# A change to a kernel

A Trainium2 kernel in raw Bass. Each change is traced through the code before it is run; then its result is given, and at the end why.

## The reference

~~~python
import numpy as np
import jax
import jax.numpy as jnp
def _softmax(x, axis=-1):
    return jax.nn.softmax(x, axis=axis)
def _gelu(x):
    return jax.nn.gelu(x, approximate=True)
def _silu(x):
    return jax.nn.silu(x)
def _sigmoid(x):
    return jax.nn.sigmoid(x)
def _layernorm(x, axis=-1, eps=1e-05):
    m = jnp.mean(x, axis=axis, keepdims=True)
    v = jnp.var(x, axis=axis, keepdims=True)
    return (x - m) / jnp.sqrt(v + eps)
def _scatter_add(tgt, idx, src, axis=0):
    return tgt.at[idx].add(src)
def _segment_sum(src, seg, n):
    return jax.ops.segment_sum(src, seg, n)
kernel_name = 'mk_adj_resnorm_d1_adj_r2_bf0363'
def setup_inputs(seed: int=0):
    np.random.seed(seed)
    _w = jnp.asarray
    def _rec_inputs():
        import jax
        import jax.numpy as jnp
        _gk = jax.random.key(seed)
        x = -0.000929 + 1 * jax.random.normal(jax.random.fold_in(_gk, 1), (8192, 128), jnp.float32)
        _a = jax.random.bernoulli(jax.random.fold_in(_gk, 2), 0.000244141, (8192, 8192))
        adj = _a.astype(jnp.int32)
        return (x, adj)
    x, adj = _rec_inputs()
    def _L0_gnn_setup():
        import jax, jax.numpy as jnp
        import numpy as np
        N = 4096
        D_IN = 128
        D_OUT = 128
        ALPHA = 0.2
        NEG = -9000000000000000.0
        key = jax.random.key(seed)
        k1, k2, k3, k4 = jax.random.split(key, 4)
        input = jax.random.normal(k1, (N, D_IN), dtype=jnp.float32)
        adj = jax.random.randint(k2, (N, N), 0, 2, dtype=jnp.int32)
        lim_w = 1.414 * np.sqrt(6.0 / (D_IN + D_OUT))
        W = jax.random.uniform(k3, (D_IN, D_OUT), jnp.float32, -lim_w, lim_w)
        lim_a = 1.414 * np.sqrt(6.0 / (2 * D_OUT + 1))
        a = jax.random.uniform(k4, (2 * D_OUT, 1), jnp.float32, -lim_a, lim_a)
        return {'input': input, 'adj': adj, 'W': W, 'a': a}
    _L0_gnn_all = _L0_gnn_setup()
    _L0_gnn_in = {k: v for k, v in _L0_gnn_all.items() if k in ('W', 'a')}
    del _L0_gnn_all
    return {'x': x, 'adj': adj, 'L0_gnn_W': _L0_gnn_in['W'], 'L0_gnn_a': _L0_gnn_in['a']}
def reference(x, adj, L0_gnn_W, L0_gnn_a):
    import jax
    import jax.numpy as jnp
    def _L0_gnn_ref(input, adj, W, a):
        import jax, jax.numpy as jnp
        import numpy as np
        N = 4096
        D_IN = 128
        D_OUT = 128
        ALPHA = 0.2
        NEG = -9000000000000000.0
        h = input @ W
        a1 = a[:D_OUT, 0]
        a2 = a[D_OUT:, 0]
        e = (h @ a1)[:, None] + (h @ a2)[None, :]
        e = jnp.where(e > 0, e, ALPHA * e)
        e = jnp.where(adj > 0, e, NEG)
        attention = jax.nn.softmax(e, axis=1)
        h_prime = attention @ h
        return jax.nn.elu(h_prime)
    x = _layernorm(x + _L0_gnn_ref(x, adj, L0_gnn_W, L0_gnn_a), axis=-1)
    return x
_drawn_inputs = setup_inputs
def setup_inputs(seed=0):
    import zlib
    import numpy as np
    out = dict(_drawn_inputs(seed))
    spreads = {}
    factors = {}
    for name, (base, spread) in spreads.items():
        noise = np.random.default_rng([zlib.crc32(name.encode()), seed]).standard_normal(out[name].shape)
        drawn = base * np.exp(spread * noise) if base else spread * noise
        out[name] = jnp.asarray(drawn.astype(out[name].dtype))
    for name, factor in factors.items():
        out[name] = (out[name] * factor).astype(out[name].dtype)
    return out
~~~

## The kernel

This version passes the check below. Parts that the changes do not touch are left out, as marked.

~~~python
from contextlib import ExitStack
import concourse.bass as bass
from concourse import mybir
SLOTS = 10
CHUNKS = 3
NEG = -9000000000000000.0
ALPHA = 0.2
EPS = 1e-5
class Steps:
    def __init__(self, eng, sem):
        self.eng, self.sem, self.n = eng, sem, 0
    def after(self, instruction):
        self.n += 1
        instruction.then_inc(self.sem, 1)
        self.eng.wait_ge(self.sem, self.n)
def hold(eng, sem, value, spare):
    eng.wait_ge(sem, value)
    eng.sem_inc(spare, 1)
def graph_attention(nc, x, adj, W, a, out):
    fp32, i32, u32, bf16 = mybir.dt.float32, mybir.dt.int32, mybir.dt.uint32, mybir.dt.bfloat16
    ACT, ALU, AX = mybir.ActivationFunctionType, mybir.AluOpType, mybir.AxisListType
    N, D = x.shape
    P = 128
    assert D == P and adj.shape[0] == N and adj.shape[1] == N
    TILES = N // P
    EDGES = CHUNKS * P
    HALF = N // 2
    BITS = 8
    FOLD = HALF // BITS
    assert FOLD == 512
    PAIR = 2
    GROUPS = 2
    BODY = PAIR * GROUPS
    BODIES = TILES // BODY
    HALVES = 2 * BODY
    LOAD_SLOTS = 4
    SQUARES = 4
    CAND = 2 * 8 * BITS
    PC = PAIR * CHUNKS
    ROW_COL, START_COL = SLOTS, SLOTS + 1
    SENT = SLOTS + 2
    adj_tiles = adj.rearrange("(t p) c -> t p c", p=P)
    out_tiles = out.rearrange("(t p) c -> p t c", p=P)
    x_tiles = x.rearrange("(t p) c -> p t c", p=P)
    with ExitStack() as stack:
        sb = lambda name, shape, dt: stack.enter_context(nc.sbuf_tensor(name, shape, dt))
        ps = lambda name, shape, dt: stack.enter_context(nc.psum_tensor(name, shape, dt))
        sem = lambda name: stack.enter_context(nc.semaphore(name))
# ... lines 49 to 52 left out
        bit_ident = sb("bit_ident", [P, BITS, P], bf16)
        bit_mask = sb("bit_mask", [P, BITS], i32)
        code_base = sb("code_base", [P, PAIR, 2, 8, BITS], i32)
        row_id = sb("row_id", [P, TILES], i32)
        offset = sb("offset", [P, P], i32)
        before = sb("before", [P, P], fp32)
        edge_iota = sb("edge_iota", [P, EDGES], i32)
        edge_id = sb("edge_id", [P, PC], i32)
        row_iota = sb("row_iota", [P, P], i32)
        slot_iota = sb("slot_iota", [P, SLOTS], i32)
        ones = sb("ones", [P, P], fp32)
        W_sb = sb("W_sb", [P, D], fp32)
        WT_sb = sb("WT_sb", [P, D], fp32)
        a_sb = sb("a_sb", [P, 2], fp32)
        a_bc = sb("a_bc", [P, 2, P], fp32)
# ... lines 68 to 90 left out
        middle = sb("middle", [P, PAIR], fp32)
        from_middle = sb("from_middle", [P, PAIR, EDGES], fp32)
        over = sb("over", [P, PAIR], fp32)
        bad = sb("bad", [P, TILES], fp32)
        cap = sb("cap", [P, GROUPS, PAIR, SLOTS], fp32)
        empty = sb("empty", [P, GROUPS, PAIR], fp32)
        sent = sb("sent", [P, PAIR, SENT], fp32)
        row_edge = sb("row_edge", [P, GROUPS, PAIR, EDGES], fp32)
        edge_in = sb("edge_in", [P, PC, SENT], fp32)
        slot_of = sb("slot_of", [P, PC], fp32)
        at_slot = sb("at_slot", [P, GROUPS, PC, SLOTS], fp32)
        own_code = sb("own_code", [P, PC, SLOTS], fp32)
        edge_code = sb("edge_code", [P, PC], fp32)
        index = sb("index", [P, GROUPS, PC], u32)
        edge_row = sb("edge_row", [P, GROUPS, PC, P], fp32)
        nb = sb("nb", [P, GROUPS + 1, PC, D], fp32)
        dot = sb("dot", [P, PC, D], fp32)
        t_edge = sb("t_edge", [P, PC], fp32)
        t_slot = sb("t_slot", [P, PC, SLOTS], fp32)
        score = sb("score", [P, PAIR, SLOTS], fp32)
        score_l = sb("score_l", [P, PAIR, SLOTS], fp32)
        score_e = sb("score_e", [P, PAIR, SLOTS], fp32)
        weight = sb("weight", [P, PAIR, SLOTS], fp32)
        share = sb("share", [P, PAIR, SLOTS], fp32)
        row_max = sb("row_max", [P, PAIR], fp32)
        w_sum = sb("w_sum", [P, PAIR], fp32)
        w_inv = sb("w_inv", [P, PAIR], fp32)
        own_share = sb("own_share", [P, PC, SLOTS], fp32)
        edge_w = sb("edge_w", [P, PC], fp32)
        spread = sb("spread", [P, PC, P], fp32)
        x_att = sb("x_att", [P, PAIR, P], fp32)
        empty_diag = sb("empty_diag", [P, PAIR, P], fp32)
        z_one = sb("z_one", [P, PAIR, D], fp32)
        z_exp = sb("z_exp", [P, PAIR, D], fp32)
        elu = sb("elu", [P, PAIR, D], fp32)
        y = sb("y", [P, PAIR, D], fp32)
# ... lines 127 to 168 left out
        fold = ps("fold", [P, LOAD_SLOTS, FOLD], fp32)
        small = ps("small", [P, 512], fp32)
        x_att_ps = ps("x_att_ps", [P, PAIR, 256], fp32)
        h_ps = ps("h_ps", [P, PAIR, 256], fp32)
        misc = ps("misc", [P, 512], fp32)
        starts_ps = misc[:, 160:160 + PAIR]
        edge_in_ps = small[:, 64:64 + PC * SENT].rearrange("p (c k) -> p c k", k=SENT)
        t_row_ps = misc[:, 192:192 + PAIR * SLOTS].rearrange("p (t k) -> p t k", k=SLOTS)
        share_ps = small[:, 256:256 + PC * SLOTS].rearrange("p (c k) -> p c k", k=SLOTS)
        x_loaded = [sem(f"x_loaded{q}") for q in range(4)]
        weights_loaded = sem("weights_loaded")
        loaded = [sem(f"loaded{s}") for s in range(LOAD_SLOTS)]
        gathered = [sem(f"gathered{g}") for g in range(GROUPS)]
        out_stored = [sem(f"out_stored{g}") for g in range(GROUPS)]
        iotas_ready = sem("iotas_ready")
        v_const = sem("v_const")
        consts_ready = sem("consts_ready")
# ... lines 186 to 216 left out
        spread_ready = sem("spread_ready")
# ... lines 218 to 236 left out
        def stage(i, g, k):
            j, place = i - (k - g + 1) // GROUPS, (g - k) % GROUPS
            return None if isinstance(j, int) and not 0 <= j < BODIES else (j, place)
        def steps(eng, step):
            for n in range(3 * GROUPS):
                step(n // GROUPS, n % GROUPS)
            with eng.Fori(3, BODIES - 1) as i:
                for g in range(GROUPS):
                    step(i, g)
            for g in range(GROUPS - 1):
                step(BODIES - 1, g)
        final = (BODIES - 1, GROUPS - 1)
        back1, back2, back3, back4 = (stage(*final, k) for k in range(1, 5))
        is_final = lambda j, g: isinstance(j, int) and (j, g) == final
        nb_of = lambda j, g: nb[:, GROUPS if is_final(j, g) else g, :, :]
        first = lambda j: isinstance(j, int) and j == 0
        count = lambda j, g: j * GROUPS + (g + 1)
        def edges_to_rows(eng, j, g):
            for c in range(PC):
                last_one = eng.tensor_scalar(edge_row[:, g, c, :], row_iota[:],
                                             edge_in[:, c, ROW_COL:ROW_COL + 1], None, ALU.is_equal)
            last_one.then_inc(edge_row_made, 1)
        with nc.Block() as block:
            @block.sync
            def _(sp):
                nc.sync.dma_start(W_sb[:], W).then_inc(weights_loaded, 16)
                with nc.allow_non_contiguous_dma(reason="256 numbers, one per partition"):
                    nc.sync.dma_start(a_sb[:, 0:1], a[D:2 * D, :]).then_inc(weights_loaded, 16)
                    nc.sync.dma_start(a_sb[:, 1:2], a[0:D, :]).then_inc(weights_loaded, 16)
                Q = TILES // 4
# ... lines 267 to 269 left out
                def step(i, g):
                    for h in range(g * 2 * PAIR, (g + 1) * 2 * PAIR):
                        if not (first(i) and h < LOAD_SLOTS):
                            sp.wait_ge(squared, i * HALVES + (h + 1 - LOAD_SLOTS))
                        tile = adj_tiles[bass.ds(i * BODY + h // 2, 1), :, (h % 2) * HALF:(h % 2 + 1) * HALF]
                        nc.sync.dma_start(adj_sb[:, h % LOAD_SLOTS, :], tile.rearrange("o p c -> (o p) c")
                                          ).then_inc(loaded[h % LOAD_SLOTS], 16)
# ... lines 277 to 282 left out
                with sp.If(n > 0):
                    with sp.Fori(0, n) as r:
# ... lines 285 to 291 left out
                        hold(sp, row_stored, (r + 1) * 16, sp_spare)
            @block.gpsimd
            def _(pool):
                nc.gpsimd.iota(offset[:], pattern=[[1, P]], base=0, channel_multiplier=-1).then_inc(iotas_ready, 1)
                nc.gpsimd.iota(code_base[:].rearrange("p t h s b -> p (t h) s b"),
                               pattern=[[0, PAIR], [-HALF, 2], [0, 8], [-FOLD, BITS]], base=N,
                               channel_multiplier=0).then_inc(iotas_ready, 1)
                nc.gpsimd.iota(row_id[:], pattern=[[P, TILES]], base=1, channel_multiplier=1).then_inc(iotas_ready, 1)
                nc.gpsimd.iota(edge_iota[:], pattern=[[1, EDGES]], base=0, channel_multiplier=0).then_inc(iotas_ready, 1)
                nc.gpsimd.iota(edge_id[:].rearrange("p (t c) -> p t c", c=CHUNKS), pattern=[[0, PAIR], [P, CHUNKS]],
                               base=0, channel_multiplier=1).then_inc(iotas_ready, 1)
                nc.gpsimd.iota(row_iota[:], pattern=[[1, P]], base=1, channel_multiplier=0).then_inc(iotas_ready, 1)
                nc.gpsimd.iota(slot_iota[:], pattern=[[1, SLOTS]], base=0, channel_multiplier=0).then_inc(iotas_ready, 1)
                pool.wait_ge(consts_ready, 1)
                def spread_weights(j, g):
                    hold(pool, edge_w_ready, count(j, g), pool_spare)
                    nc.gpsimd.tensor_tensor(spread[:], edge_row[:, g, :, :],
                                            edge_w[:].unsqueeze(2).to_broadcast([P, PC, P]),
                                            ALU.mult).then_inc(spread_ready, 1)
                def norm_factors(j, g):
                    hold(pool, stats_ready, count(j, g), pool_spare)
                    if not (first(j) and g == 0):
                        hold(pool, scaled, count(j, g) - 1, pool_spare)
                    pool.sem_clear(p_step)
                    v = Steps(pool, p_step)
                    v.after(nc.gpsimd.tensor_tensor(var_eps[:], mean_var[:, :, 1], eps_all[:], ALU.add))
                    v.after(nc.gpsimd.tensor_tensor(rstd[:], var_eps[:], minus_half[:], ALU.pow))
                    v.after(nc.gpsimd.tensor_tensor(scaled_mean[:], mean_var[:, :, 0], rstd[:], ALU.mult))
                    nc.gpsimd.tensor_tensor(shift[:], scaled_mean[:], minus_one[:], ALU.mult
                                            ).then_inc(norm_ready, 1)
                def gather(j, g):
                        hold(pool, indexed, count(j, g), pool_spare)
                        if not first(j) and not is_final(j, g):
                            hold(pool, summed, count(j, g) - GROUPS, pool_spare)
                        for c in range(PC):
                            nc.gpsimd.indirect_dma_start(
                                out=nb_of(j, g)[:, c, :], out_offset=None, in_=x[:, :],
                                in_offset=bass.IndirectOffsetOnAxis(ap=index[:, g, c:c + 1], axis=0),
                                bounds_check=N - 1, oob_is_err=False).then_inc(gathered[g], 16)
                def step(i, g):
                    p1, p2, p3 = (stage(i, g, k) for k in (1, 2, 3))
                    if p1:
                        hold(pool, edge_in_ready, count(*p1), pool_spare)
                        edges_to_rows(nc.gpsimd, *p1)
                        gather(*p1)
                    if p3:
                        norm_factors(*p3)
                    if p2:
                        spread_weights(*p2)
# ... lines 341 to 351 left out
            def _(act):
                act.wait_ge(w_turned, 1)
                nc.scalar.copy(WT_sb[:], misc[:, 0:P]).then_inc(wt_ready, 1)
                def square_half(i, g, q):
                    h = g * 2 * PAIR + q
                    act.wait_ge(loaded[h % LOAD_SLOTS], i * (16 * HALVES // LOAD_SLOTS)
                                + 16 * (h // LOAD_SLOTS + 1))
                    if not (first(i) and h < SQUARES):
                        act.wait_ge(folded, i * HALVES + (h + 1 - SQUARES))
                    if first(i) and h == SQUARES - 1:
                        act.wait_ge(s_ready, 1)
                    if q == 0 and not first(i):
                        act.wait_ge(listed, count(i, g) - GROUPS)
                    nc.scalar.activation(square[:, h % SQUARES, :], adj_sb[:, h % LOAD_SLOTS, :], ACT.Square,
                                         accum_out=half_sum[:, h:h + 1]).then_inc(squared, 1)
                def exp_weights(j, g):
                    act.wait_ge(scored, count(j, g))
                    nc.scalar.activation(weight[:], score_e[:], ACT.Exp).then_inc(weighed, 1)
                def exp_elu(j, g):
                    act.wait_ge(h_made, count(j, g))
                    nc.scalar.activation(z_exp[:], h_ps[:, :, 0:D], ACT.Exp).then_inc(elu_exp, 1)
                def distances(j, g):
                    act.wait_ge(middle_ready, count(j, g))
                    for t in range(PAIR):
                        last = nc.scalar.activation(from_middle[:, t, :], edge_iota[:], ACT.Abs,
                                                    bias=middle[:, t:t + 1])
                    last.then_inc(from_middle_made, 1)
                def copy_sums(j, g):
                    act.wait_ge(summed, count(j, g))
                    nc.scalar.copy(x_att[:], x_att_ps[:, :, 0:P]).then_inc(x_att_ready, 1)
                def scale(j, g):
                    act.wait_ge(norm_ready, count(j, g))
                    if not first(j):
                        act.wait_ge(out_stored[g], j * 16)
                    for t in range(PAIR):
                        last = nc.scalar.activation(y_out[:, g, t, :], y[:, t, :], ACT.Identity,
                                                    bias=shift[:, t:t + 1], scale=rstd[:, t:t + 1])
                    last.then_inc(scaled, 1)
                def store(j, g):
                    act.wait_ge(scaled, count(j, g))
                    nc.scalar.dma_start(out_tiles[:, bass.ds(j * BODY + g * PAIR, PAIR), :],
                                        y_out[:, g, :, :]).then_inc(out_stored[g], 16)
# ... lines 394 to 446 left out
            def _(pe):
                pe.wait_ge(weights_loaded, 48)
                pe.wait_ge(consts_ready, 1)
                nc.tensor.transpose(misc[:, 0:P], W_sb[:], ident[:]).then_inc(w_turned, 1)
                pe.wait_ge(wt_ready, 1)
                for k in range(2):
# ... lines 453 to 461 left out
                pe.wait_ge(x_mean_ready, 1)
                nc.tensor.transpose(misc[:, 0:P], x_mean_bc[:], ident[:]).then_inc(x_mean_turned, 1)
                def fold_half(i, g, q):
                    h = g * 2 * PAIR + q
                    pe.wait_ge(squared, i * HALVES + (h + 1))
                    if not (first(i) and h < LOAD_SLOTS):
                        pe.wait_ge(picked, i * HALVES + (h + 1 - LOAD_SLOTS))
                    for b in range(BITS):
                        last = nc.tensor.matmul(fold[:, h % LOAD_SLOTS, :], bit_ident[:, b, :],
                                                square[:, h % SQUARES, b * FOLD:(b + 1) * FOLD],
                                                start=b == 0, stop=b == BITS - 1)
                    last.then_inc(folded, 1)
                def chunk_of(g, c):
                    return row_edge[:, g, c // CHUNKS, (c % CHUNKS) * P:(c % CHUNKS + 1) * P]
                def count_starts(j, g):
                    pe.wait_ge(listed, count(j, g))
                    nc.tensor.matmul(starts_ps, before[:], found[:], start=True, stop=True).then_inc(starts_made, 1)
                def fill_edges(j, g):
                    pe.wait_ge(routed, count(j, g))
                    for c in range(PC):
                        last = nc.tensor.matmul(edge_in_ps[:, c, :], chunk_of(g, c), sent[:, c // CHUNKS, :],
                                                start=True, stop=True)
                    last.then_inc(edges_filled, 1)
                def send_scores(j, g):
                    pe.wait_ge(edge_row_made, count(j, g))
                    pe.wait_ge(t_ready, count(j, g))
                    for t in range(PAIR):
                        for c in range(CHUNKS):
                            last = nc.tensor.matmul(t_row_ps[:, t, :], edge_row[:, g, t * CHUNKS + c, :],
                                                    t_slot[:, t * CHUNKS + c, :],
                                                    start=c == 0, stop=c == CHUNKS - 1)
                    last.then_inc(t_sent, 1)
                def send_shares(j, g):
                    pe.wait_ge(shared, count(j, g))
                    for c in range(PC):
                        last = nc.tensor.matmul(share_ps[:, c, :], chunk_of(g, c), share[:, c // CHUNKS, :],
                                                start=True, stop=True)
                    last.then_inc(share_sent, 1)
                def sum_neighbours(j, g):
                    pe.wait_ge(spread_ready, count(j, g))
                    for t in range(PAIR):
                        for c in range(CHUNKS):
                            nc.tensor.matmul(x_att_ps[:, t, 0:P], nb_of(j, g)[:, t * CHUNKS + c, :],
                                             spread[:, t * CHUNKS + c, :], start=c == 0, stop=False)
                        last = nc.tensor.matmul(x_att_ps[:, t, 0:P], x_mean_bc[:], empty_diag[:, t, :],
                                                start=False, stop=True)
                    last.then_inc(summed, 1)
                def times_W(j, g):
                    pe.wait_ge(x_att_ready, count(j, g))
                    for t in range(PAIR):
                        last = nc.tensor.matmul(h_ps[:, t, 0:D], x_att[:, t, :], W_sb[:], start=True, stop=True)
                    last.then_inc(h_made, 1)
                def step(i, g):
# ... lines 515 to 531 left out
                def keep_warm(products):
                    for _ in range(products):
                        nc.tensor.matmul(fold[:, 0, :], bit_ident[:, 0, :], square[:, 0, 0:FOLD],
                                         start=True, stop=True)
# ... lines 536 to 570 left out
                with pe.If(n > 0):
                    with pe.Fori(0, n) as r:
                        hold(pe, row_to_pe, r * 6 + 1, pe_spare)
                        nc.tensor.transpose(misc[0:1, 0:P], key_max[:], ident[:]).then_inc(pe_to_row, 1)
                        hold(pe, row_picked, r + 1, pe_spare)
                        nc.tensor.matmul(misc[:, P:P + 1], ones[0:1, :], this_key[:], start=True, stop=True
# ... lines 577 to 583 left out
                        hold(pe, row_to_pe, r * 6 + 4, pe_spare)
                        nc.tensor.transpose(misc[0:1, 0:P], r_max[:], ident[:]).then_inc(pe_to_row, 1)
                        hold(pe, row_to_pe, r * 6 + 5, pe_spare)
                        nc.tensor.matmul(misc[:, P:P + 1], ones[0:1, :], r_negmax[:], start=True, stop=True
# ... lines 588 to 599 left out
            def _(dve):
                s = Steps(dve, v_const)
                nc.vector.memset(nb[:], 0.0)
                nc.vector.memset(ones[:], 1.0)
                nc.vector.memset(minus_half[:], -0.5)
                nc.vector.memset(minus_one[:], -1.0)
                nc.vector.memset(eps_all[:], EPS)
                for b in range(BITS):
                    nc.vector.memset(bit_mask[:, b:b + 1], 1 << b)
                dve.wait_ge(iotas_ready, 7)
                s.after(nc.vector.tensor_scalar(ident[:], offset[:], 0.0, None, ALU.is_equal))
                for b in range(BITS):
                    last = nc.vector.tensor_scalar(bit_ident[:, b, :], ident[:], float(1 << b), None, ALU.mult)
                s.after(last)
                dve.wait_ge(weights_loaded, 48)
                nc.vector.tensor_scalar(before[:], offset[:], 0.0, None, ALU.is_gt)
                nc.vector.tensor_copy(sent[:, :, ROW_COL], row_id[:, 0:1].to_broadcast([P, PAIR]))
                for k in range(2):
                    last = nc.vector.tensor_scalar(a_bc[:, k, :], ones[:], a_sb[:, k:k + 1], None, ALU.mult)
                last.then_inc(consts_ready, 1)
                dve.wait_ge(wa_made, 1)
                s.after(nc.vector.tensor_copy(wa_bc[:].rearrange("p k c -> p (k c)"), misc[:, P:3 * P]))
                product = square[:, SQUARES - 1, :].bitcast(fp32).rearrange("p (t c) -> p t c", c=D)
# ... lines 623 to 636 left out
                def pick(i, g, q):
                    h = g * 2 * PAIR + q
                    hold(dve, folded, i * HALVES + (h + 1), dve_spare)
                    v.after(nc.vector.max(top_map[:, q, :], fold[:, h % LOAD_SLOTS, :]))
                    nc.vector.max_index(top_col[:, q, :], top_map[:, q, :], fold[:, h % LOAD_SLOTS, :]
                                        ).then_inc(picked, 1)
                def lists(j, g):
# ... lines 644 to 666 left out
                    nc.vector.tensor_tensor(
                        expected[:], half_sum[:, g * 2 * PAIR:(g + 1) * 2 * PAIR:2],
                        half_sum[:, g * 2 * PAIR + 1:(g + 1) * 2 * PAIR:2], ALU.add)
                    v.after(nc.vector.tensor_scalar(is_code[:], code[:, :, 0:SLOTS], 0.0, None, ALU.is_gt))
                    v.after(nc.vector.reduce_sum(found[:], is_code[:], AX.X))
                    nc.vector.tensor_scalar(to_middle[:], found[:], -0.5, 0.5, ALU.mult, ALU.add)
                    nc.vector.tensor_scalar(half_len[:], found[:], 0.5, None, ALU.mult).then_inc(listed, 1)
                def route(j, g):
                    dve.wait_ge(starts_made, count(j, g))
                    nc.vector.scalar_tensor_tensor(middle[:], starts_ps, -1.0, to_middle[:], ALU.mult, ALU.add
                                                   ).then_inc(middle_ready, 1)
                    nc.vector.tensor_copy(sent[:, :, START_COL], starts_ps)
                    nc.vector.tensor_tensor(short[:], found[:], expected[:], ALU.not_equal)
                    v.after(nc.vector.tensor_tensor(ends[:], starts_ps, found[:], ALU.add))
                    v.after(nc.vector.tensor_scalar(over[:], ends[:], float(EDGES), None, ALU.is_gt))
                    nc.vector.tensor_tensor(bad[:, bass.ds(j * BODY + g * PAIR, PAIR)], short[:],
                                            over[:], ALU.max)
                def rows_to_edges(j, g):
                    dve.wait_ge(from_middle_made, count(j, g))
                    for t in range(PAIR):
                        last = nc.vector.tensor_scalar(row_edge[:, g, t, :], from_middle[:, t, :],
                                                       half_len[:, t:t + 1], None, ALU.is_lt)
                    last.then_inc(routed, 1)
                def indices(j, g):
                    slots = [P, PC, SLOTS]
                    dve.wait_ge(edges_filled, count(j, g))
                    if not (first(j) and g == 0):
                        dve.wait_ge(edge_row_made, count(j, g) - 1)
                    nc.vector.tensor_copy(edge_in[:], edge_in_ps).then_inc(edge_in_ready, 1)
                    dve.wait_ge(edge_in_ready, count(j, g))
                    v.after(nc.vector.tensor_tensor(slot_of[:], edge_id[:], edge_in[:, :, START_COL],
                                                    ALU.subtract))
                    v.after(nc.vector.tensor_tensor(at_slot[:, g, :, :],
                                                    slot_iota[:].unsqueeze(1).to_broadcast(slots),
                                                    slot_of[:].unsqueeze(2).to_broadcast(slots),
                                                    ALU.is_equal))
                    v.after(nc.vector.tensor_tensor(own_code[:], edge_in[:, :, 0:SLOTS],
                                                    at_slot[:, g, :, :], ALU.mult))
                    v.after(nc.vector.reduce_sum(edge_code[:], own_code[:], AX.X))
                    if not first(j):
                        dve.wait_ge(gathered[g], j * (16 * PC))
                    nc.vector.tensor_scalar(index[:, g, :], edge_code[:], -1.0, float(N),
                                            ALU.mult, ALU.add).then_inc(indexed, 1)
                    nc.vector.tensor_scalar(empty[:, g, :], found[:], 0.0, None, ALU.is_equal)
                def neighbour_scores(j, g):
                    dve.wait_ge(gathered[g], (j + 1) * (16 * PC))
                    for c in range(PC):
                        last = nc.vector.tensor_tensor_reduce(
                            out=dot[:, c, :], in0=nb_of(j, g)[:, c, :], in1=wa_bc[:, 0, :], scale=1.0, scalar=0.0,
                            op0=ALU.mult, op1=ALU.add, accum_out=t_edge[:, c:c + 1])
                    v.after(last)
                    nc.vector.tensor_tensor(t_slot[:], at_slot[:, g, :, :],
                                            t_edge[:].unsqueeze(2).to_broadcast([P, PC, SLOTS]),
                                            ALU.mult).then_inc(t_ready, 1)
                def scores(j, g):
                    slots = [P, PAIR, SLOTS]
                    dve.wait_ge(t_sent, count(j, g))
                    mine = s_all[:, bass.ds(j * BODY + g * PAIR, PAIR)]
                    v.after(nc.vector.tensor_tensor(score[:], t_row_ps, mine.unsqueeze(2).to_broadcast(slots),
                                                    ALU.add))
                    v.after(nc.vector.scalar_tensor_tensor(score_l[:], score[:], ALPHA, score[:],
                                                           ALU.mult, ALU.max))
                    v.after(nc.vector.tensor_tensor(score_l[:], score_l[:], cap[:, g, :, :], ALU.min))
                    v.after(nc.vector.reduce_max(row_max[:], score_l[:], AX.X))
                    nc.vector.tensor_tensor(score_e[:], score_l[:],
                                            row_max[:].unsqueeze(2).to_broadcast(slots),
                                            ALU.subtract).then_inc(scored, 1)
                def weights(j, g):
                    dve.wait_ge(weighed, count(j, g))
                    v.after(nc.vector.reduce_sum(w_sum[:], weight[:], AX.X))
                    v.after(nc.vector.reciprocal(w_inv[:], w_sum[:]))
                    nc.vector.tensor_tensor(share[:], weight[:],
                                            w_inv[:].unsqueeze(2).to_broadcast([P, PAIR, SLOTS]),
                                            ALU.mult).then_inc(shared, 1)
                def edge_weights(j, g):
                    dve.wait_ge(share_sent, count(j, g))
                    for t in range(PAIR):
                        nc.vector.tensor_scalar(empty_diag[:, t, :], ident[:], empty[:, g, t:t + 1], None, ALU.mult)
                    v.after(nc.vector.tensor_tensor(own_share[:], share_ps, at_slot[:, g, :, :], ALU.mult))
                    nc.vector.reduce_sum(edge_w[:], own_share[:], AX.X).then_inc(edge_w_ready, 1)
                def finish(j, g):
                    mine = bass.ds(j * BODY + g * PAIR, PAIR)
# ... lines 749 to 762 left out
                def fresh_steps():
                    nonlocal v
                    dve.sem_clear(v_step)
                    v = Steps(dve, v_step)
# ... lines 767 to 820 left out
                rows_to_edges(*final)
                dve.wait_ge(spread_ready, count(*back3))
                edges_to_rows(nc.vector, *back1)
                neighbour_scores(*back1)
                indices(*final)
                dve.wait_ge(spread_ready, count(*back2))
                edges_to_rows(nc.vector, *final)
                scores(*back1)
# ... lines 829 to 837 left out
                finish(*final)
                dve.wait_ge(indexed, BODIES * GROUPS)
                nc.vector.tensor_tensor(key[:], bad[:], row_id[:], ALU.mult)
                nc.vector.reduce_sum(n_bad_f[:], bad[:], AX.X).then_inc(bad_counted, 1)
# ... lines 842 to 845 left out
                with dve.If(n > 0):
# ... lines 847 to 851 left out
                    with dve.Fori(0, n) as r:
# ... lines 853 to 856 left out
                        v.after(nc.vector.reduce_max(this_key[:], misc[0:1, 0:P], AX.X))
                        nc.vector.tensor_scalar(this_row[:], this_key[:], -1.0, None, ALU.add).then_inc(row_picked, 1)
                        hold(dve, pe_to_row, r * 8 + 2, dve_spare)
                        v.after(nc.vector.tensor_copy(key_bc[:], misc[:, P:P + 1]))
# ... lines 861 to 866 left out
                        v.after(nc.vector.tensor_copy(s_bc[:], misc[:, P + 1:P + 2]))
                        nc.vector.tensor_scalar(mask[:], adj_row[:], 0.0, None, ALU.is_gt).then_inc(row_to_pe, 1)
                        v.after(nc.vector.tensor_scalar(r_score[:], t_all[:], s_bc[:, 0:1], None, ALU.add))
                        nc.vector.scalar_tensor_tensor(r_lrelu[:], r_score[:], ALPHA, r_score[:], ALU.mult, ALU.max)
# ... lines 871 to 881 left out
                        hold(dve, pe_to_row, r * 8 + 7, dve_spare)
                        nc.vector.tensor_copy(r_x[:], x_att_ps[:, 0, 0:1]).then_inc(row_to_pe, 1)
                        v.after(nc.vector.reciprocal(r_inv[:], misc[0:1, 0:1]))
                        hold(dve, pe_to_row, r * 8 + 8, dve_spare)
                        v.after(nc.vector.tensor_scalar(r_z[:], h_ps[0:1, 0, 0:D], r_inv[:, 0:1], None, ALU.mult))
                        nc.vector.tensor_scalar(r_zneg[:], r_z[:], 0.0, None, ALU.min).then_inc(row_to_act, 1)
                        hold(dve, act_to_row, r * 2 + 2, dve_spare)
                        v.after(nc.vector.scalar_tensor_tensor(r_elu[:], r_z[:], 0.0, r_zexp[:], ALU.max, ALU.add))
# ... lines 890 to 896 left out
_INS = ['x', 'adj', 'L0_gnn_W', 'L0_gnn_a']
_OUTS = [((8192, 128), 'float32')]
def kernel(**inputs):
# ... lines 900 to 905 left out
    for name in _INS:
        a = _np.ascontiguousarray(inputs[name])
        arrays[f"in_{name}"] = a
        args.append(nc.dram_tensor(f"in_{name}", a.shape, _mybir.dt.from_np(a.dtype), kind="ExternalInput").ap())
    for i, (shape, dtype) in enumerate(_OUTS):
        dt = _mybir.dt.from_np(_np.dtype(dtype))
        args.append(nc.dram_tensor(f"out_{i}", shape, dt, kind="ExternalOutput").ap())
# ... lines 913 to 916 left out
~~~

## The check

Each version is built for the chip and then run in the instruction-level simulator with its race detector on. The run must end, and the outputs must be finite and agree with the reference within bounds. A version can fail by a data race, a semaphore race, a deadlock, NaN or inf, wrong values, a read of memory that it has not written, or a refusal by the build. The simulator fills memory that was never written with NaN and refuses most reads of bytes that still belong to an earlier tile. The race detector takes semaphore waits and drains, with what follows from them, as order. Queue order serves between TensorE's matmuls and transposes, except in the row-tile case below; on another engine it does not order a compute instruction's write after an earlier compute instruction's read, whatever the distance. It also counts as data races, when nothing orders them, two engines on one PSUM bank and 32-partition quadrant, reads included; two matmuls from different row tiles of one tiling mode into one bank and quadrant; and two Pool instructions in which different Q7 cores both read or both write the same 16 partitions, the cores being counted from each operand's start partition. A wait on an engine's compute instruction covers its earlier compute instructions. Most reads of SBUF or PSUM bytes last written under another tensor's name are refused, padding included.

## Change 1, to the kernel above

~~~diff
--- before.py
+++ after.py
@@ -2,7 +2,7 @@
 import concourse.bass as bass
 from concourse import mybir
 SLOTS = 10
-CHUNKS = 3
+CHUNKS = 5
 NEG = -9000000000000000.0
 ALPHA = 0.2
 EPS = 1e-5
@@ -23,7 +23,6 @@
     P = 128
     assert D == P and adj.shape[0] == N and adj.shape[1] == N
     TILES = N // P
-    EDGES = CHUNKS * P
     HALF = N // 2
     BITS = 8
     FOLD = HALF // BITS
@@ -36,7 +35,15 @@
     LOAD_SLOTS = 4
     SQUARES = 4
     CAND = 2 * 8 * BITS
-    PC = PAIR * CHUNKS
+    EDGES = CHUNKS * P // PAIR
+    def pieces(t):
+        for c in range(CHUNKS):
+            lo, hi = max(c * P, t * EDGES), min((c + 1) * P, (t + 1) * EDGES)
+            if lo < hi:
+                yield c, lo - c * P, hi - c * P, lo - t * EDGES
+    SPANS = [[piece[0] for piece in pieces(t)] for t in range(PAIR)]
+    SPAN = len(SPANS[0])
+    assert all(len(span) == SPAN for span in SPANS)
     ROW_COL, START_COL = SLOTS, SLOTS + 1
     SENT = SLOTS + 2
     adj_tiles = adj.rearrange("(t p) c -> t p c", p=P)
@@ -57,8 +64,9 @@
         offset = sb("offset", [P, P], i32)
         before = sb("before", [P, P], fp32)
         edge_iota = sb("edge_iota", [P, EDGES], i32)
-        edge_id = sb("edge_id", [P, PC], i32)
-        row_iota = sb("row_iota", [P, P], i32)
+        edge_id = sb("edge_id", [P, CHUNKS], i32)
+        tile_edge = sb("tile_edge", [P, PAIR], fp32)
+        row_iota = sb("row_iota", [P, PAIR * P], i32)
         slot_iota = sb("slot_iota", [P, SLOTS], i32)
         ones = sb("ones", [P, P], fp32)
         W_sb = sb("W_sb", [P, D], fp32)
@@ -96,17 +104,17 @@
         empty = sb("empty", [P, GROUPS, PAIR], fp32)
         sent = sb("sent", [P, PAIR, SENT], fp32)
         row_edge = sb("row_edge", [P, GROUPS, PAIR, EDGES], fp32)
-        edge_in = sb("edge_in", [P, PC, SENT], fp32)
-        slot_of = sb("slot_of", [P, PC], fp32)
-        at_slot = sb("at_slot", [P, GROUPS, PC, SLOTS], fp32)
-        own_code = sb("own_code", [P, PC, SLOTS], fp32)
-        edge_code = sb("edge_code", [P, PC], fp32)
-        index = sb("index", [P, GROUPS, PC], u32)
-        edge_row = sb("edge_row", [P, GROUPS, PC, P], fp32)
-        nb = sb("nb", [P, GROUPS + 1, PC, D], fp32)
-        dot = sb("dot", [P, PC, D], fp32)
-        t_edge = sb("t_edge", [P, PC], fp32)
-        t_slot = sb("t_slot", [P, PC, SLOTS], fp32)
+        edge_in = sb("edge_in", [P, CHUNKS, SENT], fp32)
+        slot_of = sb("slot_of", [P, CHUNKS], fp32)
+        at_slot = sb("at_slot", [P, GROUPS, CHUNKS, SLOTS], fp32)
+        own_code = sb("own_code", [P, CHUNKS, SLOTS], fp32)
+        edge_code = sb("edge_code", [P, CHUNKS], fp32)
+        index = sb("index", [P, GROUPS, CHUNKS], u32)
+        edge_row = sb("edge_row", [P, GROUPS, PAIR, SPAN, P], fp32)
+        nb = sb("nb", [P, GROUPS + 1, CHUNKS, D], fp32)
+        dot = sb("dot", [P, CHUNKS, D], fp32)
+        t_edge = sb("t_edge", [P, CHUNKS], fp32)
+        t_slot = sb("t_slot", [P, CHUNKS, SLOTS], fp32)
         score = sb("score", [P, PAIR, SLOTS], fp32)
         score_l = sb("score_l", [P, PAIR, SLOTS], fp32)
         score_e = sb("score_e", [P, PAIR, SLOTS], fp32)
@@ -115,9 +123,9 @@
         row_max = sb("row_max", [P, PAIR], fp32)
         w_sum = sb("w_sum", [P, PAIR], fp32)
         w_inv = sb("w_inv", [P, PAIR], fp32)
-        own_share = sb("own_share", [P, PC, SLOTS], fp32)
-        edge_w = sb("edge_w", [P, PC], fp32)
-        spread = sb("spread", [P, PC, P], fp32)
+        own_share = sb("own_share", [P, CHUNKS, SLOTS], fp32)
+        edge_w = sb("edge_w", [P, CHUNKS], fp32)
+        spread = sb("spread", [P, PAIR, SPAN, P], fp32)
         x_att = sb("x_att", [P, PAIR, P], fp32)
         empty_diag = sb("empty_diag", [P, PAIR, P], fp32)
         z_one = sb("z_one", [P, PAIR, D], fp32)
@@ -172,9 +180,9 @@
         h_ps = ps("h_ps", [P, PAIR, 256], fp32)
         misc = ps("misc", [P, 512], fp32)
         starts_ps = misc[:, 160:160 + PAIR]
-        edge_in_ps = small[:, 64:64 + PC * SENT].rearrange("p (c k) -> p c k", k=SENT)
+        edge_in_ps = small[:, 64:64 + CHUNKS * SENT].rearrange("p (c k) -> p c k", k=SENT)
         t_row_ps = misc[:, 192:192 + PAIR * SLOTS].rearrange("p (t k) -> p t k", k=SLOTS)
-        share_ps = small[:, 256:256 + PC * SLOTS].rearrange("p (c k) -> p c k", k=SLOTS)
+        share_ps = small[:, 256:256 + CHUNKS * SLOTS].rearrange("p (c k) -> p c k", k=SLOTS)
         x_loaded = [sem(f"x_loaded{q}") for q in range(4)]
         weights_loaded = sem("weights_loaded")
         loaded = [sem(f"loaded{s}") for s in range(LOAD_SLOTS)]
@@ -252,9 +260,10 @@
         first = lambda j: isinstance(j, int) and j == 0
         count = lambda j, g: j * GROUPS + (g + 1)
         def edges_to_rows(eng, j, g):
-            for c in range(PC):
-                last_one = eng.tensor_scalar(edge_row[:, g, c, :], row_iota[:],
-                                             edge_in[:, c, ROW_COL:ROW_COL + 1], None, ALU.is_equal)
+            for t in range(PAIR):
+                for k, c in enumerate(SPANS[t]):
+                    last_one = eng.tensor_scalar(edge_row[:, g, t, k, :], row_iota[:, t * P:(t + 1) * P],
+                                                 edge_in[:, c, ROW_COL:ROW_COL + 1], None, ALU.is_equal)
             last_one.then_inc(edge_row_made, 1)
         with nc.Block() as block:
             @block.sync
@@ -298,16 +307,17 @@
                                channel_multiplier=0).then_inc(iotas_ready, 1)
                 nc.gpsimd.iota(row_id[:], pattern=[[P, TILES]], base=1, channel_multiplier=1).then_inc(iotas_ready, 1)
                 nc.gpsimd.iota(edge_iota[:], pattern=[[1, EDGES]], base=0, channel_multiplier=0).then_inc(iotas_ready, 1)
-                nc.gpsimd.iota(edge_id[:].rearrange("p (t c) -> p t c", c=CHUNKS), pattern=[[0, PAIR], [P, CHUNKS]],
-                               base=0, channel_multiplier=1).then_inc(iotas_ready, 1)
-                nc.gpsimd.iota(row_iota[:], pattern=[[1, P]], base=1, channel_multiplier=0).then_inc(iotas_ready, 1)
+                nc.gpsimd.iota(edge_id[:], pattern=[[P, CHUNKS]], base=0, channel_multiplier=1).then_inc(iotas_ready, 1)
+                nc.gpsimd.iota(row_iota[:], pattern=[[1, PAIR * P]], base=1, channel_multiplier=0).then_inc(iotas_ready, 1)
                 nc.gpsimd.iota(slot_iota[:], pattern=[[1, SLOTS]], base=0, channel_multiplier=0).then_inc(iotas_ready, 1)
                 pool.wait_ge(consts_ready, 1)
                 def spread_weights(j, g):
                     hold(pool, edge_w_ready, count(j, g), pool_spare)
-                    nc.gpsimd.tensor_tensor(spread[:], edge_row[:, g, :, :],
-                                            edge_w[:].unsqueeze(2).to_broadcast([P, PC, P]),
-                                            ALU.mult).then_inc(spread_ready, 1)
+                    for t in range(PAIR):
+                        mine = edge_w[:, SPANS[t][0]:SPANS[t][0] + SPAN]
+                        last = nc.gpsimd.tensor_tensor(spread[:, t, :, :], edge_row[:, g, t, :, :],
+                                                       mine.unsqueeze(2).to_broadcast([P, SPAN, P]), ALU.mult)
+                    last.then_inc(spread_ready, 1)
                 def norm_factors(j, g):
                     hold(pool, stats_ready, count(j, g), pool_spare)
                     if not (first(j) and g == 0):
@@ -323,7 +333,7 @@
                         hold(pool, indexed, count(j, g), pool_spare)
                         if not first(j) and not is_final(j, g):
                             hold(pool, summed, count(j, g) - GROUPS, pool_spare)
-                        for c in range(PC):
+                        for c in range(CHUNKS):
                             nc.gpsimd.indirect_dma_start(
                                 out=nb_of(j, g)[:, c, :], out_offset=None, in_=x[:, :],
                                 in_offset=bass.IndirectOffsetOnAxis(ap=index[:, g, c:c + 1], axis=0),
@@ -471,38 +481,37 @@
                                                 square[:, h % SQUARES, b * FOLD:(b + 1) * FOLD],
                                                 start=b == 0, stop=b == BITS - 1)
                     last.then_inc(folded, 1)
-                def chunk_of(g, c):
-                    return row_edge[:, g, c // CHUNKS, (c % CHUNKS) * P:(c % CHUNKS + 1) * P]
                 def count_starts(j, g):
                     pe.wait_ge(listed, count(j, g))
                     nc.tensor.matmul(starts_ps, before[:], found[:], start=True, stop=True).then_inc(starts_made, 1)
                 def fill_edges(j, g):
                     pe.wait_ge(routed, count(j, g))
-                    for c in range(PC):
-                        last = nc.tensor.matmul(edge_in_ps[:, c, :], chunk_of(g, c), sent[:, c // CHUNKS, :],
-                                                start=True, stop=True)
+                    for t in range(PAIR):
+                        for c, lo, hi, e in pieces(t):
+                            last = nc.tensor.matmul(edge_in_ps[lo:hi, c, :], row_edge[:, g, t, e:e + hi - lo],
+                                                    sent[:, t, :], start=True, stop=True)
                     last.then_inc(edges_filled, 1)
                 def send_scores(j, g):
                     pe.wait_ge(edge_row_made, count(j, g))
                     pe.wait_ge(t_ready, count(j, g))
                     for t in range(PAIR):
-                        for c in range(CHUNKS):
-                            last = nc.tensor.matmul(t_row_ps[:, t, :], edge_row[:, g, t * CHUNKS + c, :],
-                                                    t_slot[:, t * CHUNKS + c, :],
-                                                    start=c == 0, stop=c == CHUNKS - 1)
+                        for k, c in enumerate(SPANS[t]):
+                            last = nc.tensor.matmul(t_row_ps[:, t, :], edge_row[:, g, t, k, :], t_slot[:, c, :],
+                                                    start=k == 0, stop=k == SPAN - 1)
                     last.then_inc(t_sent, 1)
                 def send_shares(j, g):
                     pe.wait_ge(shared, count(j, g))
-                    for c in range(PC):
-                        last = nc.tensor.matmul(share_ps[:, c, :], chunk_of(g, c), share[:, c // CHUNKS, :],
-                                                start=True, stop=True)
+                    for t in range(PAIR):
+                        for c, lo, hi, e in pieces(t):
+                            last = nc.tensor.matmul(share_ps[lo:hi, c, :], row_edge[:, g, t, e:e + hi - lo],
+                                                    share[:, t, :], start=True, stop=True)
                     last.then_inc(share_sent, 1)
                 def sum_neighbours(j, g):
                     pe.wait_ge(spread_ready, count(j, g))
                     for t in range(PAIR):
-                        for c in range(CHUNKS):
-                            nc.tensor.matmul(x_att_ps[:, t, 0:P], nb_of(j, g)[:, t * CHUNKS + c, :],
-                                             spread[:, t * CHUNKS + c, :], start=c == 0, stop=False)
+                        for k, c in enumerate(SPANS[t]):
+                            nc.tensor.matmul(x_att_ps[:, t, 0:P], nb_of(j, g)[:, c, :], spread[:, t, k, :],
+                                             start=k == 0, stop=False)
                         last = nc.tensor.matmul(x_att_ps[:, t, 0:P], x_mean_bc[:], empty_diag[:, t, :],
                                                 start=False, stop=True)
                     last.then_inc(summed, 1)
@@ -606,6 +615,8 @@
                 nc.vector.memset(eps_all[:], EPS)
                 for b in range(BITS):
                     nc.vector.memset(bit_mask[:, b:b + 1], 1 << b)
+                for t in range(PAIR):
+                    nc.vector.memset(tile_edge[:, t:t + 1], float(t * EDGES))
                 dve.wait_ge(iotas_ready, 7)
                 s.after(nc.vector.tensor_scalar(ident[:], offset[:], 0.0, None, ALU.is_equal))
                 for b in range(BITS):
@@ -613,7 +624,7 @@
                 s.after(last)
                 dve.wait_ge(weights_loaded, 48)
                 nc.vector.tensor_scalar(before[:], offset[:], 0.0, None, ALU.is_gt)
-                nc.vector.tensor_copy(sent[:, :, ROW_COL], row_id[:, 0:1].to_broadcast([P, PAIR]))
+                nc.vector.tensor_copy(sent[:, :, ROW_COL], row_id[:, 0:PAIR])
                 for k in range(2):
                     last = nc.vector.tensor_scalar(a_bc[:, k, :], ones[:], a_sb[:, k:k + 1], None, ALU.mult)
                 last.then_inc(consts_ready, 1)
@@ -675,7 +686,7 @@
                     dve.wait_ge(starts_made, count(j, g))
                     nc.vector.scalar_tensor_tensor(middle[:], starts_ps, -1.0, to_middle[:], ALU.mult, ALU.add
                                                    ).then_inc(middle_ready, 1)
-                    nc.vector.tensor_copy(sent[:, :, START_COL], starts_ps)
+                    nc.vector.tensor_tensor(sent[:, :, START_COL], starts_ps, tile_edge[:], ALU.add)
                     nc.vector.tensor_tensor(short[:], found[:], expected[:], ALU.not_equal)
                     v.after(nc.vector.tensor_tensor(ends[:], starts_ps, found[:], ALU.add))
                     v.after(nc.vector.tensor_scalar(over[:], ends[:], float(EDGES), None, ALU.is_gt))
@@ -688,7 +699,7 @@
                                                        half_len[:, t:t + 1], None, ALU.is_lt)
                     last.then_inc(routed, 1)
                 def indices(j, g):
-                    slots = [P, PC, SLOTS]
+                    slots = [P, CHUNKS, SLOTS]
                     dve.wait_ge(edges_filled, count(j, g))
                     if not (first(j) and g == 0):
                         dve.wait_ge(edge_row_made, count(j, g) - 1)
@@ -704,19 +715,19 @@
                                                     at_slot[:, g, :, :], ALU.mult))
                     v.after(nc.vector.reduce_sum(edge_code[:], own_code[:], AX.X))
                     if not first(j):
-                        dve.wait_ge(gathered[g], j * (16 * PC))
+                        dve.wait_ge(gathered[g], j * (16 * CHUNKS))
                     nc.vector.tensor_scalar(index[:, g, :], edge_code[:], -1.0, float(N),
                                             ALU.mult, ALU.add).then_inc(indexed, 1)
                     nc.vector.tensor_scalar(empty[:, g, :], found[:], 0.0, None, ALU.is_equal)
                 def neighbour_scores(j, g):
-                    dve.wait_ge(gathered[g], (j + 1) * (16 * PC))
-                    for c in range(PC):
+                    dve.wait_ge(gathered[g], (j + 1) * (16 * CHUNKS))
+                    for c in range(CHUNKS):
                         last = nc.vector.tensor_tensor_reduce(
                             out=dot[:, c, :], in0=nb_of(j, g)[:, c, :], in1=wa_bc[:, 0, :], scale=1.0, scalar=0.0,
                             op0=ALU.mult, op1=ALU.add, accum_out=t_edge[:, c:c + 1])
                     v.after(last)
                     nc.vector.tensor_tensor(t_slot[:], at_slot[:, g, :, :],
-                                            t_edge[:].unsqueeze(2).to_broadcast([P, PC, SLOTS]),
+                                            t_edge[:].unsqueeze(2).to_broadcast([P, CHUNKS, SLOTS]),
                                             ALU.mult).then_inc(t_ready, 1)
                 def scores(j, g):
                     slots = [P, PAIR, SLOTS]
~~~

### Trace

1. Hunks in order.
- CHUNKS 3→5; EDGES becomes `CHUNKS * P // PAIR`; PC is gone; `pieces`, SPANS and SPAN are new.
- edge_id becomes [P,5]; tile_edge [P,2] is new; row_iota grows to [P,256].
- edge_in, slot_of, at_slot, own_code, edge_code, index, nb, dot, t_edge, t_slot, own_share and edge_w go from 6 chunks to 5; edge_row and spread become [.., 2, 3, 128].
- edge_in_ps and share_ps (bank of `small`) shrink to 60 and 50 columns.
- edges_to_rows, the iotas, spread_weights, the gather count, four PE functions, the DVE constants, route, indices and neighbour_scores follow; gathered counts by 80 instead of 96.

2. Numbers of `pieces`. EDGES = 5*128//2 = 320.
- t=0 covers 0..320: (0,0,128,0), (1,0,128,128), (2,0,64,256).
- t=1 covers 320..640: c=2 has lo=320, hi=384, giving (2,64,128,0); c=3 gives (3,0,128,64); c=4 gives (4,0,128,192).

SPANS = [[0,1,2],[2,3,4]], SPAN = 3, so the assert holds. The last local range is 192..320, inside row_edge's 320 columns. EDGES is defined before `edge_iota` uses it, and no printed line between the two definitions needs it.

3. Does each edge row of the PSUM tile get written before `nc.vector.tensor_copy(edge_in[:], edge_in_ps)`? Chunks 0, 1, 3 and 4 are written on partitions 0:128; chunk 2 on 0:64 by t=0 and 64:128 by t=1. All 128×5×12 values are covered, columns 64..124. share_ps is covered the same way in columns 256..306. There is no overlap, and both sit in one 2 KiB bank.

4. Are the new half-chunk matmuls legal and unordered with nothing? `edge_in_ps[lo:hi, c, :]` with lhsT [128,64] has K=128 and M=64, output starting at partition 0 or 64. The Trainium skill's TensorE page takes the column tile from the output's start partition, at 0/32/64/96, so 64 is allowed. Both operands start at SBUF partition 0, so every matmul is on one row tile and the row-tile collision does not arise; the two halves write disjoint quadrants. Each is a single `start=True, stop=True`. Under the PSUM page's rule, a first_mm clears bits, not data, on quadrants 0-1 or 2-3, and no accumulating group is printed in `small`. The first half's data survives.

5. Semaphores on these: `last.then_inc(edges_filled, 1)` rides on t=1, c=4, the last issued matmul. The PSUM and TensorE pages say matmuls complete in program order, so the wait covers all six. The same holds for share_sent.

6. Row identity. `sent[:, :, ROW_COL]` now copies `row_id[:, 0:PAIR]`: row_id is 1+p+128t, so tile 0 sends 1..128 and tile 1 sends 129..256. row_iota is 1..256 and edges_to_rows compares the slice `t*P:(t+1)*P`. For chunk 2, partition 10 carries an id ≤128 and matches only in edge_row[t=0,k=2]; partition 70 carries ≥129 and matches only in edge_row[t=1,k=0]. An unfilled edge has id 0 and matches neither. The shared chunk therefore does not leak between tiles. row_id is read after `dve.wait_ge(iotas_ready, 7)`; the Pool block still issues seven iotas (offset, code_base, row_id, edge_iota, edge_id, row_iota, slot_iota).

7. Slot arithmetic. edge_id is 128c+p over 0..639. START_COL is now starts + tile_edge, tile_edge being 0 and 320. For tile 1, local edge 5 of a row starting at 4: position 325 is chunk 2 partition 69, edge_id 325, start 324, slot 1. Correct. An unfilled edge with edge_id below 10 may match a slot, but its codes are 0; edge_code 0 gives index 8192, beyond `bounds_check=N - 1`, and the row of nb keeps zeros or an older finite row, multiplied later by edge_row 0.

8. Is tile_edge read in time? Two memsets on [P,1] columns write both columns on DVE. The later `s.after(... ident ...)` waits on a later DVE instruction, which covers the earlier ones; route comes far after. The new tensor_tensor has one PSUM input (starts_ps) and one SBUF input, both starting at partition 0, with fp32 SBUF output: legal on VectorE. Its write to sent replaces the old copy at the same place, so the `routed` increment after it covers fill_edges' read.

9. Does the write into sent race with the previous fill_edges? The prior round's DVE wait on edges_filled in indices precedes the next route on the DVE queue in the order the final section shows; the steady-state order lies in left-out lines, but the same access existed there with the same bytes.

10. Gather counts. Five DMAs each add 16, so one gather adds 80. neighbour_scores waits for (j+1)*80 and indices for j*80: first trip 80, j=7 640, last j=15 1280. The wait for j is reached before any later gather on that g, because that gather needs `indexed`, which comes after it. No PC is left in the printed code; unseen lines are not judged.

11. Pool's spread is now two instructions. t=0 uses edge_w columns 0:3, t=1 uses 2:5; shapes [128,3,128] agree, all in SBUF. They write disjoint halves of spread, and both operands start at partition 0, so each Q7 core stays on its own 16 partitions. Increment is on the second instruction, and a wait on it covers the first. So reads of edge_w and edge_row by t=0 are inside `spread_ready` for the DVE waits in the tail (`count(*back3)`, `count(*back2)`).

12. Is spread rewritten while sum_neighbours reads it? Pool waits edge_w_ready, which follows share_sent; whether the previous sum_neighbours precedes send_shares on PE is in the left-out PE step. The accesses span the same buffer as before with the order of the calls untouched, and no wait in that chain was removed.

13. Accumulations. send_scores: per t, k=0 starts and k=2 stops, using t_slot[:, c] with c from SPANS; t=1 uses chunks 2,3,4. sum_neighbours: k=0 starts, two more, then the empty_diag matmul stops. Groups are consecutive per t, so a second start in the misc bank clears bits only after the first group is done. Edge 70 of chunk 2 contributes to t=0 with edge_row 0, hence spread 0 and finite nb (nb was memset, gathers write x).

14. Capacity. Before, 384 edges per tile; now 320 for a mean of 256 edges with spread 16, four deviations away. If exceeded, `over` compares local ends with 320 and marks the row bad, which feeds the one-row repair, most of whose lines are unseen. from_middle, edge_iota and row_edge all use 320, and overfull rows cannot reach the other tile's slots. This outcome is unlikely over 64 tiles and stays handled.

15. Values up to 640 and 256 are exact in fp32; space shrinks in most tensors, only row_iota adds 512 bytes and the new tile_edge 8. `chunk_of` has no printed user left.

16. Weighing: no printed line yields a fault. The riskiest access is the chunk shared between tiles, two 64-partition matmuls into edge_in_ps chunk 2; it is closed by `for c, lo, hi, e in pieces(t)` with the id comparison against `row_iota[:, t * P:(t + 1) * P]`. Remaining risk lies in the builder's handling of the output at partition 64 and in unseen uses of the removed names. The forecast is a pass.

Verdict before the run: it passes the check (chance of passing: 87 in 100).

### Result

The version passed the check.

## Why change 1 passed

A near version failed with a data race:

~~~text
PsumBankConflict: PSUM bank conflict (core 0): PE WRITE(misc) and the earlier PE WRITE(misc) both use PSUM bank 7, partitions 0-31, and nothing orders them: the earlier instruction is PE instruction #159 and engine PE is only synchronized with PE instructions through #148. PSUM collision: two Tensor Engine matmuls from different row tiles (stationary operands at SBUF partitions 0 and 64, tiling mode 64x128) write the same PSUM bank quadrant (partitions 0-127 and 0-127) without ordering. The PE array runs different row tiles of one tiling mode concurrently; on trn2 this is NRT error 1004 (PSUM_COLLISION) at 4 or more fp32 columns per matmul and silently wrong sums at 1-2 columns.
[cut]
~~~

From that version to this one (the hunks that bear on the fault; 3 others are left out):

~~~diff
--- before.py
+++ after.py
@@ -64,5 +67,5 @@
         edge_id = sb("edge_id", [P, CHUNKS], i32)
         tile_edge = sb("tile_edge", [P, PAIR], fp32)
-        row_iota = sb("row_iota", [P, P], i32)
+        row_iota = sb("row_iota", [P, PAIR * P], i32)
         slot_iota = sb("slot_iota", [P, SLOTS], i32)
         ones = sb("ones", [P, P], fp32)
@@ -108,5 +111,5 @@
         edge_code = sb("edge_code", [P, CHUNKS], fp32)
         index = sb("index", [P, GROUPS, CHUNKS], u32)
-        edge_row = sb("edge_row", [P, GROUPS, CHUNKS, P], fp32)
+        edge_row = sb("edge_row", [P, GROUPS, PAIR, SPAN, P], fp32)
         nb = sb("nb", [P, GROUPS + 1, CHUNKS, D], fp32)
         dot = sb("dot", [P, CHUNKS, D], fp32)
@@ -258,7 +261,8 @@
         count = lambda j, g: j * GROUPS + (g + 1)
         def edges_to_rows(eng, j, g):
-            for c in range(CHUNKS):
-                last_one = eng.tensor_scalar(edge_row[:, g, c, :], row_iota[:],
-                                             edge_in[:, c, ROW_COL:ROW_COL + 1], None, ALU.is_equal)
+            for t in range(PAIR):
+                for k, c in enumerate(SPANS[t]):
+                    last_one = eng.tensor_scalar(edge_row[:, g, t, k, :], row_iota[:, t * P:(t + 1) * P],
+                                                 edge_in[:, c, ROW_COL:ROW_COL + 1], None, ALU.is_equal)
             last_one.then_inc(edge_row_made, 1)
         with nc.Block() as block:
@@ -490,9 +496,7 @@
                     pe.wait_ge(t_ready, count(j, g))
                     for t in range(PAIR):
-                        of_tile = list(pieces(t))
-                        for c, lo, hi, e in of_tile:
-                            last = nc.tensor.matmul(t_row_ps[:, t, :], edge_row[lo:hi, g, c, :],
-                                                    t_slot[lo:hi, c, :], start=e == 0,
-                                                    stop=c == of_tile[-1][0])
+                        for k, c in enumerate(SPANS[t]):
+                            last = nc.tensor.matmul(t_row_ps[:, t, :], edge_row[:, g, t, k, :], t_slot[:, c, :],
+                                                    start=k == 0, stop=k == SPAN - 1)
                     last.then_inc(t_sent, 1)
                 def send_shares(j, g):
@@ -506,7 +510,7 @@
                     pe.wait_ge(spread_ready, count(j, g))
                     for t in range(PAIR):
-                        for c, lo, hi, e in pieces(t):
-                            nc.tensor.matmul(x_att_ps[:, t, 0:P], nb_of(j, g)[lo:hi, c, :],
-                                             spread[lo:hi, c, :], start=e == 0, stop=False)
+                        for k, c in enumerate(SPANS[t]):
+                            nc.tensor.matmul(x_att_ps[:, t, 0:P], nb_of(j, g)[:, c, :], spread[:, t, k, :],
+                                             start=k == 0, stop=False)
                         last = nc.tensor.matmul(x_att_ps[:, t, 0:P], x_mean_bc[:], empty_diag[:, t, :],
                                                 start=False, stop=True)
@@ -621,5 +625,5 @@
                 dve.wait_ge(weights_loaded, 48)
                 nc.vector.tensor_scalar(before[:], offset[:], 0.0, None, ALU.is_gt)
-                nc.vector.tensor_copy(sent[:, :, ROW_COL], row_id[:, 0:1].to_broadcast([P, PAIR]))
+                nc.vector.tensor_copy(sent[:, :, ROW_COL], row_id[:, 0:PAIR])
                 for k in range(2):
                     last = nc.vector.tensor_scalar(a_bc[:, k, :], ones[:], a_sb[:, k:k + 1], None, ALU.mult)
~~~

The place most likely to break is chunk 2, which both tiles share: partitions 0 to 63 belong to tile 0, 64 to 127 to tile 1. A matmul that contracts over an edge chunk could take only its own half, and the near version did: `edge_row[lo:hi, g, c, :]` with `t_slot[lo:hi, c, :]`. For tile 1 that puts the stationary operand at SBUF partition 64, and for tile 0 at 0, both accumulating into `misc` over all output partitions. The message names these: "stationary operands at SBUF partitions 0 and 64, tiling mode 64x128", bank 7, unordered. Among the printed lines only the two chunk-2 matmuls of send_scores fit, whose `t_row_ps` is in `misc`; `nb_of(j, g)[lo:hi, c, :]` had the same form in `x_att_ps`.

This version contracts over all 128 partitions: `edge_row[:, g, t, k, :], t_slot[:, c, :]`. The other tile's edges are zeroed by comparing with `row_iota[:, t * P:(t + 1) * P]` against ids made distinct by `row_id[:, 0:PAIR]`. No 64-row tile remains in the printed lines. fill_edges and send_shares still split chunk 2, but on the output side: column tiles in disjoint quadrants, stationary operands starting at partition 0.

The deciding rule, that different row tiles may not access one bank and quadrant at once, stands in the Trainium skill's PSUM page and the message.

The trace in hindsight. Step 4 decided it for fill_edges ("every matmul is on one row tile"), and steps 6 and 13 gave the zeroing that lets send_scores and sum_neighbours contract over all 128 partitions; the trace did not say that this is what avoids row tiles there. The printed part of the final section, which step 9 cites for its order, calls no `route`. Steps 9, 12 and 14 leaned on left-out lines: the order of the steady loop, the PE step and most of the repair. The pass settles the builder's handling of the output at partition 64 and the unseen uses of removed names, for the simulator only; on a chip this is not run.

To carry over. When two tiles come to share a 128-row chunk, check whether any matmul slices the contraction partitions: halves starting at 0 and 64 are different row tiles and, in one tiling mode, may not write one PSUM bank and quadrant unordered, while zero-masked full-height operands, or halves split on the output partitions, avoid that.
